# A change to a kernel

A Trainium2 kernel in raw Bass. Each change is traced through the code before it is run; then its result is given, and at the end why.

## The inputs

From the reference program:

~~~python
kernel_name = 'mk_sandwich_d1_jaxref_r8_60c4e7'
~~~

The reference program's inputs, by name, type and shape:

~~~text
L0_attn_x: float32 [2, 1024, 128]
L0_attn_Wq: float32 [128, 1024]
L0_attn_Wk: float32 [128, 1024]
L0_attn_Wv: float32 [128, 1024]
L0_attn_Wo: float32 [1024, 128]
L0_attn_bo: float32 [128]
L0_attn_rel_pos_bias: float32 [16, 128]
L0_ffn_Wfc_s: float32 [128, 512]
L0_ffn_bfc_s: float32 [512]
L0_ffn_Wproj_s: float32 [512, 128]
L0_ffn_bproj_s: float32 [128]
L0_ffn_Wr: float32 [128, 8]
L0_ffn_Wfc: float32 [8, 128, 512]
L0_ffn_bfc: float32 [8, 512]
L0_ffn_Wproj: float32 [8, 512, 128]
L0_ffn_bproj: float32 [8, 128]
~~~

## The kernel

This version passes the check below. Parts that the changes do not touch are left out, as marked.

~~~python
from contextlib import ExitStack
import concourse.bass as bass
from concourse import mybir
def transformer_block(
    nc: bass.Bass,
    x: bass.AP,
    Wqk: bass.AP,
    Wv: bass.AP,
    Wo2: bass.AP,
    bo: bass.AP,
    rel_steps: bass.AP,
    layer_bias: bass.AP,
# ... lines 13 to 18 left out
):
# ... lines 20 to 24 left out
    P = 128
    B, T, D = x.shape
    H = rel_steps.shape[1]
    HD = Wv.shape[1]
    DH = HD // H
    PAIRS = H // 2
    NB = B * T // P
    QB = T // P
    HI_BY_ACT = 3
    S = B * QB
    CH = 4
    W = CH * P
    NC = QB // CH
# ... lines 38 to 41 left out
    NCH = NB // CH
# ... lines 43 to 48 left out
    assert (P, D, DH, B, NC) == (128, 128, 64, 2, 2)
    LAG_PE = 2
    LAG_ACT = 2
    LAG_DVE = 2
    GROUPS = [1 if i < CH else 2 for i in range(QB)]
    G_UNIT = sum(GROUPS)
    G_HEAD = B * G_UNIT
    def group_of(s, g):
        return (s // QB) * G_UNIT + sum(GROUPS[: s % QB]) + g
    PV_SLOT = {}
# ... lines 59 to 98 stand in the diff
            found.append((h - 1, True, *slots[s + S]))
        if s in slots and odd is not False:
            found.append((h, False, *slots[s]))
        return found
    v_dram = nc.dram_tensor("v_scratch", (B * T, HD), f32, kind="Internal").ap()
    inv_dram = nc.dram_tensor("inv_scratch", (B * NC, W), f32, kind="Internal").ap()
    gate_dram = nc.dram_tensor("gate_scratch", (E, B * T), f32, kind="Internal").ap()
    ctx = ExitStack()
    with ctx:
        def sb(name, shape, dt=f32):
            return ctx.enter_context(nc.sbuf_tensor(name, shape, dt))
# ... lines 110 to 113 left out
        x_sb = sb("x_sb", [P, NB, D])
        normed = sb("normed", [P, NB, D])
        acc = sb("acc", [P, NB, D])
        nT_hi = sb("nT_hi", [P, B * T], f32r)
        nT_lo = sb("nT_lo", [P, B * T], f32r)
        wqk = sb("wqk", [P, H, 2 * DH])
# ... lines 120 to 122 left out
        wo = sb("wo", [P, PAIRS, D])
        far = sb("far", [P, H])
        bias_all = sb("bias_all", [P, H, 2 * P])
        bias_b = [sb(f"bias_{b}", [P, T]) for b in range(B)]
        q_hl = [sb(f"q_hl{b}", [P, T], f32r) for b in range(B)]
        k_hl = [sb(f"k_hl{b}", [P, 2, T], f32r) for b in range(B)]
        v_raw = [sb(f"v_raw{b}", [P, QB, DH]) for b in range(B)]
        v_hl = [sb(f"v_hl{b}", [P, QB, 2 * DH], f32r) for b in range(B)]
# ... lines 131 to 137 stand in the diff
                for b in range(B)]
        inv_all = [[sb(f"inv_all{b}{c}", [P, W]) for c in range(NC)] for b in range(B)]
        row_min = sb("row_min", [P, S])
        row_sum = sb("row_sum", [P, S])
        row_inv = sb("row_inv", [P, S])
        ident = sb("ident", [P, P])
        bo_all = sb("bo_all", [P, D])
# ... lines 145 to 160 left out
        hidden = [[probs[2 * i + k // 2][:, (k % 2) * W:(k % 2 + 1) * W] for k in range(HB)] for i in range(2)]
# ... lines 162 to 169 left out
        first = sb("first", [P, NB])
# ... lines 171 to 173 left out
                     for i in range(2)]
        gated = [o_pair[0][c] for c in range(2)]
        acc_T = acc[:].rearrange("p t d -> p (t d)")
        offset = sb("offset", [P, NB])
        shift = sb("shift", [P, NB])
        score_ps = pb("score_ps", [P, 2 * T])
        trans_ps = [pb(f"trans_ps{r}", [P, W]) for r in range(2)]
# ... lines 181 to 188 stand in the diff
        def scores_of(i):
            return score_ps[:, i * W:(i + 1) * W] if i < CH else score_ps[:, (i % 2) * T + scores_at(i):(i % 2 + 1) * T]
        def scores_before(i):
            banks_of = lambda j: {j} if j < CH else {2 * (j % 2), 2 * (j % 2) + 1}
            return max(j for j in range(i - QB, i) if banks_of(j % QB) & banks_of(i)) + 1
        act_passed = sem("act_passed")
        dve_passed = sem("dve_passed")
        pool_passed = sem("pool_passed")
        x_loaded = [sem(f"x_loaded{c}") for c in range(NCH)]
# ... lines 198 to 230 left out
        qk_psum = sem("qk_psum")
        qk_hi = sem("qk_hi")
        qk_lo = sem("qk_lo")
        q_copied = [sem(f"q_copied{b}") for b in range(B)]
        acc_added = sem("acc_added")
# ... lines 236 to 251 left out
        inv_psum = sem("inv_psum")
        inv_evac = sem("inv_evac")
        inv_loaded = [[sem(f"inv_loaded{b}{c}") for c in range(NC)] for b in range(B)]
        qk_raw_ready = sem("qk_raw_ready")
# ... lines 256 to 286 left out
        def _(sp):
            def load_x(c):
                sp.dma_start(x_sb[:, CH * c:CH * (c + 1), :],
                             x_blocks[:, CH * c:CH * (c + 1), :]).then_inc(x_loaded[c], 16)
            load_x(0)
            load_x(1)
            sp.dma_start(wqk[:], Wqk).then_inc(wqk_loaded, 16)
            load_x(2)
            load_x(3)
            sp.dma_start(bias_all[:, 0:1, :], rel_steps[:, 0:1, :]).then_inc(bias_loaded[0], 16)
            sp.dma_start(bias_all[:, 1:H, :], rel_steps[:, 1:H, :]).then_inc(bias_loaded[1], 16)
            sp.dma_start(wo[:], Wo2).then_inc(wo_loaded, 16)
# ... lines 299 to 307 left out
            def place_q(h, b):
                sp.wait_ge(qk_lo, h * (2 * B) + 2 * b + 2)
                for part in range(2):
                    sp.dma_start(q_hl[b][part * DH:(part + 1) * DH, :].bitcast(f32),
                                 k_hl[b][0:DH, part, :].bitcast(f32)).then_inc(q_copied[b], 16)
            def place_k(h, b):
                sp.wait_ge(q_copied[b], h * 32 + 32)
                sp.dma_start(k_hl[b][0:DH, :, :].bitcast(f32), k_hl[b][DH:P, :, :].bitcast(f32))\
                  .then_inc(k_copied[b], 16)
            def store_inv(h, b, c):
                sp.wait_ge(inv_evac, h * (B * NC) + b * NC + c + 1)
                if not (isinstance(h, int) and h == 0):
                    sp.sem_inc(sp_passed, 1)
                    sp.wait_ge(inv_loaded[b][c], h * 16)
                sp.dma_start(bass.AP(inv_dram.tensor, (b * NC + c) * W, [[P, CH], [1, P]]),
                             inv_row[:, b * NC + c, :]).then_inc(inv_stored[b][c], 16)
            def load_inv(h, b, c, m, odd):
                if not odd and b == 0 and not (isinstance(h, int) and h == 0):
                    sp.wait_ge(o_ready, (m - 1) * (B * NC) + (c + 1 if c == 0 else B * NC))
                    sp.sem_inc(sp_passed, 1)
                sp.wait_ge(inv_stored[b][c], h * 16 + 16)
                sp.dma_start(inv_all[b][c][half_of(odd), :],
                             bass.AP(inv_dram.tensor, (b * NC + c) * W, [[0, DH], [1, W]])).then_inc(inv_loaded[b][c], 16)
            def iteration(h, m, odd):
                first, last = isinstance(h, int) and h == 0, isinstance(h, int) and h == H - 1
                if not first:
                    load_inv(h - 1, 1, 0, m, not odd)
# ... lines 335 to 340 stand in the diff
                if not first:
                    load_inv(h - 1, 1, 1, m, not odd)
                if not last:
                    sp.wait_ge(v_ready, h * B + 1)
                    load_v(h + 1, 0)
                store_inv(h, 0, 0)
                load_inv(h, 0, 0, m, odd)
                if not last:
                    place_q(h + 1, 0)
                store_inv(h, 0, 1)
                if not last:
                    place_k(h + 1, 0)
                load_inv(h, 0, 1, m, odd)
                store_inv(h, 1, 0)
            for t in range(NB):
                store_v(t)
                if t == 5:
                    place_q(0, 0)
                if t == 7:
                    place_k(0, 0)
# ... lines 361 to 367 stand in the diff
            def load_expert(i, wf, wp):
                sp.dma_start(wfc_raw[i], wf).then_inc(moe_w_loaded[i], 16)
                sp.dma_start(wproj_raw[i], wp).then_inc(moe_w_loaded[i], 16)
            sp.wait_ge(v_ready, (H - 1) * B + 1)
            sp.wait_ge(min_ready, (H - 1) * S + QB)
            load_expert(0, Wfc_s, Wproj_s.rearrange("(k p) n -> p k n", p=P))
            sp.wait_ge(v_ready, H * B)
            sp.wait_ge(min_ready, H * S)
# ... lines 376 to 382 left out
            def load_gates(e, i):
                if not (isinstance(e, int) and e <= 2):
# ... lines 385 to 389 left out
            for j in range(CH):
                sp.dma_start(bass.AP(gate_dram.tensor, j * P, [[B * T, E], [W, NCH], [1, P]]),
# ... lines 392 to 395 left out
            with sp.Fori(3, NE - 1, 2) as e:
# ... lines 397 to 405 left out
        def _(pool):
# ... lines 407 to 409 left out
                ins.then_inc(pool_done, 1)
                pool.wait_ge(pool_done, own[0])
            then_wait(pool.memset(ident[:], 0.0))
            pool.affine_select(out=ident[:], in_=ident[:], compare_op=ALU.not_equal, fill=1.0, base=0,
                               pattern=[[-1, P]], channel_multiplier=1).then_inc(ident_ready, 1)
            def root(n, lo, hi):
# ... lines 416 to 422 stand in the diff
                pool.wait_ge(wqk_hi_done, h + 1)
                pool.sem_inc(pool_passed, 1)
                pool.tensor_tensor(wqk_lo, wqk[:, h, :], wqk_hi, ALU.subtract).then_inc(wqk_ready, 1)
            def shape_bias(h):
                then_wait(pool.tensor_scalar(bias_all[:, h, :], bias_all[:, h, :], far[:, h:h + 1], SCALE,
                                             ALU.subtract, ALU.mult))
# ... lines 429 to 434 left out
            def zero_pads():
                for c in range(NC):
                    for part in (pT_hi, pT_lo):
                        zero = part[c][:, CH * c + CH - 1, (CH - 2) * P:(CH - 1) * P]
                        pool.tensor_scalar(zero, ident[:], 0.0, None, ALU.mult).then_inc(zeros_ready, 1)
# ... lines 440 to 445 left out
                pool.tensor_tensor(v_hl[b][:, :, DH:2 * DH], v_raw[b][:], v_hl[b][:, :, 0:DH],
                                   ALU.subtract).then_inc(v_ready, 1)
            def split_qk(h, b, half):
                n = h * (2 * B) + 2 * b + half
                cols = slice(half * W, (half + 1) * W)
                pool.wait_ge(qk_raw_ready, n + 1)
# ... lines 452 to 461 stand in the diff
                pair = o_pair[b][c][:]
                pool.wait_ge(o_copied, u + 1)
                pool.sem_inc(pool_passed, 1)
                pool.wait_ge(o_kept, u + 1)
                pool.sem_inc(pool_passed, 1)
                pool.tensor_tensor(pair, pair, kept[b][c], ALU.add).then_inc(o_added, 1)
                pool.wait_ge(inv_loaded[b][c], m * 32)
                pool.sem_inc(pool_passed, 1)
                pool.wait_ge(o_added, n + 1)
# ... lines 471 to 484 stand in the diff
                for _, _, b, c in own_and_carried(NORM_SLOT, s, h, odd):
                    normalise_pair(m, b, c)
                if s == 1:
                    if carried:
                        pool.wait_ge(min_ready, h * S)
                    take_bias(h, 1)
                if s == 5:
                    if carried:
                        pool.wait_ge(oT_psum, h * (B * NC))
                    split_v(h, 1)
                if s == 0 and not carried:
                    pool.wait_ge(bias_loaded[1], 16)
                    then_wait(pool.tensor_copy(far[:, 1:H], bias_all[:, 1:H, 0]))
                elif not carried:
                    shape_bias(s)
                if s in (2, QB - 1) and not carried:
                    b = s // (QB - 1)
                    pool.wait_ge(bo_loaded, 16)
                    pool.tensor_copy(acc[:, QB * b:QB * (b + 1), :],
                                     bo_all[:].unsqueeze(1).broadcast_to([P, QB, D])).then_inc(acc_started, 1)
                if s == QB and not last:
                    pool.wait_ge(min_ready, h * S + QB)
# ... lines 507 to 517 left out
            pool.wait_ge(wqk_scaled, 1)
            split_wqk(0)
            pool.memset(bias_b[1][:, 0:T - 2 * P], 0.0).then_inc(far_zeroed, 1)
            split_qk(0, 0, 0)
            split_qk(0, 0, 1)
            zero_pads()
            pool.wait_ge(bias_loaded[0], 16)
# ... lines 525 to 535 stand in the diff
                    pool.wait_ge(fc_psum, (e - 1) * (NCH * HB))
                pool.sem_inc(pool_passed, 1)
                pool.tensor_copy(wfc_hi[i], wfc_raw[i]).then_inc(wfc_hi_done, 1)
                pool.wait_ge(wfc_hi_done, e + 1)
                pool.tensor_tensor(wfc_lo[i], wfc_raw[i], wfc_hi[i], ALU.subtract).then_inc(wfc_ready, 1)
            def split_wproj(e, i):
                if not (isinstance(e, int) and e < 2):
# ... lines 543 to 547 left out
            def add_expert(e, c):
                pool.wait_ge(gated_ready, e * NCH + c + 1)
                if not (isinstance(e, int) and e == 1):
                    pool.wait_ge(moe_added, (e - 2) * NCH + c + 1)
                cols = slice(c * W, (c + 1) * W)
                pool.sem_inc(pool_passed, 1)
                pool.tensor_tensor(acc_T[:, cols], acc_T[:, cols], gated[c % 2][:], ALU.add).then_inc(moe_added, 1)
# ... lines 555 to 564 left out
            normalise_pair(PAIRS, 1, 0)
            pool.wait_ge(oT_psum, H * B * NC - 1)
            split_wfc(0, 0)
            root(2, 0, QB)
            normalise_pair(PAIRS, 1, 1)
# ... lines 570 to 575 left out
            with pool.Fori(2, NE - 2, 2) as e:
# ... lines 577 to 586 left out
        def _(act):
            act.dma_start(wv[:], Wv).then_inc(wv_loaded, 16)
            act.dma_start(bo_all[:], bass.AP(bo.tensor, 0, [[0, P], [1, D]])).then_inc(bo_loaded, 16)
            def nT_evac(n, c):
                act.wait_ge(nT_psum, n * NCH + c + 1)
                act.activation(nT_hi[:, c * W:(c + 1) * W], trans_ps[c % 2][:], ACT.Copy)\
# ... lines 593 to 601 stand in the diff
                    act.wait_ge(v_stored[t % 4], 16 * (t // 4))
                act.activation(probs[t % 4][:, 0:W], banks[(2 * t) % 4], ACT.Copy).then_inc(v_evac_act, 1)
            act.wait_ge(ident_ready, 1)
            act.activation(warm[:], ident[:, 0:1], ACT.Exp)
            act.wait_ge(wv_loaded, 16)
            act.activation(wv_hi, wv[:], ACT.Copy).then_inc(wv_hi_done, 1)
# ... lines 608 to 610 left out
            act.activation(wqk[:, :, 0:DH], wqk[:, :, 0:DH], ACT.Copy, scale=SCALE).then_inc(wqk_scaled, 1)
            copy_v(0)
            copy_v(1)
            nT_evac(0, 2)
            copy_v(2)
            copy_v(3)
            nT_evac(0, 3)
            evacuate_qk(0, 0, 0)
            copy_v(4)
            copy_v(5)
# ... lines 621 to 626 stand in the diff
                    act.wait_ge(v_stored[s], 16 * (NB // 4))
                act.wait_ge(min_ready, h * S + s + 1)
                act.activation(probs[s % 4][:, 0:n], scores_of(s % QB)[:, 0:n], ACT.Exp,
                               bias=row_min[:, s:s + 1], scale=-1.0,
                               accum_out=row_sum[:, s:s + 1]).then_inc(probs_ready, 1)
            def split_hi(h, s, at):
                b, i = divmod(s, QB)
                c, q = divmod(i, CH)
                u = h * (B * NC) + b * NC + c
                used = not (isinstance(u, int) and u < NC)
                if c == 0 and q == 0 and used:
                    act.wait_ge(oT_psum, u - (NC - 1))
                for g in range(GROUPS[i]):
                    if c and used and (q == 0 or g):
                        if g and q == CH - 1:
                            act.wait_ge(oT_psum, u - (NC - 1))
                        else:
                            act.wait_ge(far_used, (h * B + b - 1) * CH + (q + 2 if g else 1))
                    k = group_of(s, g)
                    m = min(CH, i + 1 - CH * g)
                    act.wait_ge(pT_psum, h * G_HEAD + k + 1)
# ... lines 648 to 654 stand in the diff
            def copy_other(h, b, c, j0, j1, m, odd):
                if j1 < CH * (c + 1):
                    return
                if not odd and b == 0 and not (isinstance(h, int) and h == 0):
                    act.wait_ge(wo_psum, (m - 1) * (B * NC) + (NC if c == 0 else B * NC))
# ... lines 660 to 670 stand in the diff
                elif carried:
                    split_hi(h - 1, s - LAG_ACT + S, s)
                for n, before, *part in own_and_carried(PV_SLOT, s, h):
                    copy_other(n, *part, m, odd != before)
                exp(h, s)
                for part in qk_at(h, s, last):
                    evacuate_qk(*part)
# ... lines 678 to 684 stand in the diff
                    act.activation(normed[:, t, :], x_sb[:, t, :], ACT.Identity, bias=offset[:, t:t + 1],
                                   scale=rstd[:, t:t + 1]).then_inc(moe_in_ready, 1)
            for s in range(S, TAIL):
                if s - LAG_ACT < S:
                    split_hi(H - 1, s - LAG_ACT, s)
                if s in PV_SLOT:
# ... lines 691 to 697 stand in the diff
            def hidden_units(e, c):
                def high(k):
                    act.wait_ge(hidden_ready, e * (NCH * HB) + c * HB + k + 1)
                    if k == 0 and not (isinstance(e, int) and e == 0 and c < 2):
                        act.wait_ge(moe_psum, e * NCH + c - 1)
                    act.sem_inc(act_passed, 1)
                    act.activation(hidden_hi[c % 2][k], hidden[c % 2][k], ACT.Copy).then_inc(hidden_hi_act, 1)
                for k in range(HB):
                    act.wait_ge(fc_psum, e * (NCH * HB) + c * HB + k + 1)
                    if not (isinstance(e, int) and e == 0 and c < 2):
# ... lines 708 to 723 left out
            with act.Fori(1, NE) as e:
# ... lines 725 to 734 left out
        def _(dve):
# ... lines 736 to 740 left out
            def moments(src, lo, hi, first=0):
                for t in range(lo, hi):
                    last = dve.bn_stats(stats[:, t, :], src[:, t - first, :])
                then_wait(last)
                for t in range(lo, hi):
                    last = dve.bn_aggr(mv[:, t, :], stats[:, t, :])
                then_wait(last)
                dve.tensor_scalar(var_eps[:, lo:hi], mv[:, lo:hi, 1], EPS, None, ALU.add).then_inc(var_ready, 1)
# ... lines 749 to 754 left out
            def normalise(dst, src, lo, hi, first=0):
                for t in range(lo, hi):
                    last = dve.tensor_scalar(dst[:, t, :], src[:, t - first, :], mv[:, t, 0:1], rstd[:, t:t + 1],
                                             ALU.subtract, ALU.mult)
                return last
            def nT_evac(n, c):
                dve.wait_ge(nT_hi_ready, n * NCH + c + 1)
                dve.tensor_tensor(nT_lo[:, c * W:(c + 1) * W], trans_ps[c % 2][:],
                                  nT_hi[:, c * W:(c + 1) * W], ALU.subtract).then_inc(nT_ready, 1)
            def copy_v(t):
# ... lines 765 to 767 left out
                dve.tensor_copy(probs[t % 4][:, W:2 * W], banks[(2 * t + 1) % 4]).then_inc(v_evac_dve, 1)
            for c in range(NCH):
                dve.wait_ge(x_loaded[c], 16)
                moments(x_sb, CH * c, CH * (c + 1))
                inverse_std(0, CH * c, CH * (c + 1))
                normalise(normed, x_sb, CH * c, CH * (c + 1)).then_inc(normed_ready, 1)
# ... lines 774 to 786 left out
            def row_minimum(h, s):
# ... lines 788 to 790 left out
                dve.wait_ge(scores_ready, h * S + s + 1)
                if i == 0:
                    dve.wait_ge(bias_ready, h * B + b + 1)
                    if isinstance(h, int) and h == 0:
# ... lines 795 to 799 left out
            def split_lo(h, s):
                b, i = divmod(s, QB)
                c, q = divmod(i, CH)
                for g in range(GROUPS[i]):
# ... lines 804 to 806 left out
                    dve.wait_ge(pT_hi_ready, h * G_HEAD + k + 1)
                    dve.tensor_tensor(pT_lo[c][dst], trans_ps[k % 2][:, 0:m * P].rearrange("p (m q) -> p m q", q=P),
                                      pT_hi[c][dst], ALU.subtract).then_inc(pT_ready, 1)
            def invert_sums(h, b, c):
                u = h * (B * NC) + b * NC + c
                rows = slice(QB * b + CH * c, QB * b + CH * (c + 1))
                if not (isinstance(h, int) and h == 0):
                    dve.wait_ge(inv_evac, u - B * NC + 1)
                    dve.sem_inc(dve_passed, 1)
                dve.wait_ge(probs_ready, h * S + QB * b + CH * c + CH)
                dve.reciprocal(row_inv[:, rows], row_sum[:, rows]).then_inc(inv_ready, 1)
            def keep_half(h, b, c, j0, j1, m, odd):
                if j1 < CH * (c + 1):
                    return
                if not odd and (b, c) == (0, 0) and not (isinstance(h, int) and h == 0):
# ... lines 822 to 826 left out
            def add_pair(m, b, c):
                n = (m - 1) * (B * NC) + b * NC + c
                if isinstance(n, int) and n == 0:
                    dve.wait_ge(acc_started, B)
                dve.wait_ge(wo_psum, n + 1)
                blocks = acc[:, QB * b + CH * c:QB * b + CH * (c + 1), :]
                dve.sem_inc(dve_passed, 1)
                dve.tensor_tensor(blocks, shared_ps[:].rearrange("p (t d) -> p t d", d=D), blocks, ALU.add)\
                   .then_inc(acc_added, 1)
            def slot(h, s, carried, last, m, odd):
                row_minimum(h, s)
                if s >= LAG_DVE:
                    split_lo(h, s - LAG_DVE)
                elif carried:
                    split_lo(h - 1, s - LAG_DVE + S)
                for n, before, *part in own_and_carried(PV_SLOT, s, h):
                    keep_half(n, *part, m, odd != before)
                for n, _, b, c in own_and_carried(INV_SLOT, s, h):
                    invert_sums(n, b, c)
                for _, _, b, c in own_and_carried(WO_SLOT, s, h, odd):
                    add_pair(m, b, c)
# ... lines 848 to 857 stand in the diff
                                                    scalar=rstd[:, t:t + 1], in1=x_sb[:, t, :],
                                                    op0=ALU.mult, op1=ALU.add)
                then_wait(last)
                moments(x_sb, lo, hi)
            def scale_and_offset(n, lo, hi):
                inverse_std(n, lo, hi)
                dve.scalar_tensor_tensor(out=offset[:, lo:hi], in0=mv[:, lo:hi, 0], scalar=-1.0,
                                         in1=rstd[:, lo:hi], op0=ALU.mult, op1=ALU.mult).then_inc(offset_ready, 1)
            for s in range(S, TAIL):
                if s - LAG_DVE < S:
                    split_lo(H - 1, s - LAG_DVE)
                if s in PV_SLOT:
# ... lines 870 to 882 stand in the diff
            for c in range(NC):
                nT_evac(1, c)
            add_normed(1)
            scale_and_offset(2, QB, NB)
            def split_hidden(e, c):
                for k in range(HB):
                    raw, hi, lo = (a[c % 2][k] for a in (hidden, hidden_hi, hidden_lo))
                    if k == 0 and not (isinstance(e, int) and e == 0 and c < 2):
# ... lines 891 to 900 left out
            def gate_expert(e, c, i):
                cols = slice(c * W, (c + 1) * W)
                bias = layer_bias_T[:, bass.ds(NE * HB + e, 1)]
                dve.wait_ge(moe_psum, e * NCH + c + 1)
                if isinstance(e, int) and e == 0:
                    dve.tensor_scalar(acc_T[:, cols], trans_ps[c % 2][:], bias, None, ALU.add)\
# ... lines 907 to 910 left out
                if not (isinstance(e, int) and e == 1 and c < 2):
                    dve.wait_ge(moe_added, (e - 1) * NCH + c - 1)
                dve.sem_inc(dve_passed, 1)
                dve.scalar_tensor_tensor(out=gated[c % 2][:], in0=trans_ps[c % 2][:], scalar=bias,
                                         in1=gate_rows[i][:, cols], op0=ALU.add, op1=ALU.mult)\
# ... lines 916 to 933 left out
            for i in range(2):
# ... lines 935 to 937 left out
                then_wait(dve.tensor_reduce(first[:], pick[i], AX, ALU.max))
                then_wait(dve.tensor_tensor(pick[i], pick[i], each(first[:]), ALU.is_equal))
# ... lines 940 to 943 left out
            then_wait(dve.tensor_tensor(first[:], top[0][:], top[1][:], ALU.add))
            then_wait(dve.reciprocal(first[:], first[:]))
            for i in range(2):
                then_wait(dve.tensor_tensor(top[i][:], top[i][:], first[:], ALU.mult))
# ... lines 948 to 957 left out
            for t in range(NB):
                dve.tensor_scalar(x_sb[:, t, :], x_sb[:, t, :], shift[:, t:t + 1], None, ALU.subtract)
# ... lines 960 to 967 left out
            with dve.Fori(2, NE - 2, 2) as e:
                expert(e, 0, e - 1)
                expert(e + 1, 1, e)
            def out_moments(c):
                dve.wait_ge(moe_out_psum, c + 1)
                moments(moe_out[c].rearrange("p (t d) -> p t d", d=D), CH * c, CH * (c + 1), CH * c)
            def add_x(c):
                lo, hi = CH * c, CH * (c + 1)
                dve.wait_ge(out_normed, c + 1)
                dve.tensor_tensor(normed[:, lo:hi, :], normed[:, lo:hi, :], x_sb[:, lo:hi, :], ALU.add)\
# ... lines 978 to 995 left out
        def _(pe):
# ... lines 997 to 1000 left out
            def transposes(n, c):
# ... lines 1002 to 1007 left out
                for j in range(CH):
                    last = pe.transpose(trans_ps[c % 2][:, j * P:(j + 1) * P], normed[:, CH * c + j, :], ident[:])
                last.then_inc(nT_psum, 1)
            def project_qk(h, b, half):
                pe.wait_ge(wqk_ready, h + 1)
                cols = slice(b * T + half * W, b * T + (half + 1) * W)
                three(shared_ps[:], wqk_hi, wqk_lo, nT_hi[:, cols], nT_lo[:, cols]).then_inc(qk_psum, 1)
            pe.wait_ge(ident_ready, 1)
            def values_of_all(t):
# ... lines 1017 to 1020 left out
                for half in range(2):
                    if t >= 2:
                        pe.wait_ge(v_evac_act if half == 0 else v_evac_dve, t - 1)
                    cols, rows = slice(half * W, (half + 1) * W), slice(t * P, (t + 1) * P)
                    three(banks[(2 * t + half) % 4], nT_hi[:, rows], nT_lo[:, rows],
                          wv_hi[:, cols], wv_lo[:, cols]).then_inc(v_psum, 1)
# ... lines 1027 to 1030 left out
                if t % 2:
                    transposes(0, 2 + t // 2)
            project_qk(0, 0, 0)
            values_of_all(4)
            values_of_all(5)
            pe.wait_ge(qk_raw_ready, 1)
            project_qk(0, 0, 1)
# ... lines 1038 to 1059 stand in the diff
                    pe.wait_ge(k_copied[b], h * 16 + 16)
                if not (isinstance(h, int) and h == 0 and s < CH):
                    pe.wait_ge(probs_ready, h * S + s - i + scores_before(i))
                q = q_hl[b][:, i * P:(i + 1) * P]
                n = P * max(i + 1, 2)
                at = 0
                for end in [n] if n <= W else [W - scores_at(i), n]:
                    for part in range(2):
                        last = pe.matmul(scores_of(i)[:, at:end], q, k_hl[b][:, part, at:end],
# ... lines 1069 to 1078 stand in the diff
                if g == 0:
                    pe.wait_ge(probs_ready, h * S + s + 1)
                if not (isinstance(h, int) and h == 0 and k < 2):
# ... lines 1082 to 1088 stand in the diff
                last.then_inc(pT_psum, 1)
            def values(h, b, c, j0, j1):
                u = h * (B * NC) + b * NC + c
                nk = CH * (c + 1)
                if j0 == 0:
                    pe.wait_ge(pT_ready, h * G_HEAD + group_of(QB * b + CH * c + CH - 1, c) + 1)
                    if c == 0:
                        pe.wait_ge(v_ready, h * B + b + 1)
                    if isinstance(u, int) and u == 0:
# ... lines 1098 to 1101 left out
                for j in range(j0, j1):
                    q0 = min(max(0, j - CH * c), CH - 2) * P
                    for part in (pT_hi, pT_lo):
                        last = pe.matmul(out_ps[:, q0:W], v_hl[b][:, j, :], part[c][:, j, q0:W],
                                         start=j == 0 and part is pT_hi, stop=j == nk - 1 and part is pT_lo)
# ... lines 1107 to 1110 left out
            def project_out(m, b, c, j0, j1):
                if isinstance(m, int) and m == 1 and (b, c, j0) == (0, 0, 0):
                    pe.wait_ge(wo_loaded, 16)
                if j0 == 0:
                    pe.wait_ge(o_ready, (m - 1) * (B * NC) + b * NC + c + 1)
                for j in range(j0, j1):
                    last = pe.matmul(shared_ps[:, j * P:(j + 1) * P], o_pair[b][c][:, j * P:(j + 1) * P],
                                     wo[:, m - 1, :], start=True, stop=True)
                if j1 == CH:
                    last.then_inc(wo_psum, 1)
            def fillers(h, s, last, m, odd):
                pieces = []
# ... lines 1123 to 1132 stand in the diff
                pieces = fillers(h, s, last, m, odd)
                n, t = (h, s - LAG_PE) if s >= LAG_PE else (h - 1, s - LAG_PE + S)
                if s >= LAG_PE or carried:
                    for g in range(GROUPS[t % QB]):
                        transpose_probs(n, t, g, own_and_carried(TURN_SLOT, s, h))
                        if pieces:
                            pieces.pop(0)()
                for piece in pieces:
                    piece()
            def iteration(h, m, odd):
                for s in range(S):
# ... lines 1144 to 1150 stand in the diff
                        transpose_probs(H - 1, s - LAG_PE, g)
                if s in PV_SLOT:
# ... lines 1153 to 1159 stand in the diff
            def logits():
                pe.wait_ge(wr_ready, 1)
                pe.wait_ge(nT_ready, 2 * NCH)
                for t in range(NB):
                    for part in (nT_hi, nT_lo):
                        last = pe.matmul(out_ps[:, 2 * E * t:2 * E * t + 4 * DH], part[:, t * P:(t + 1) * P],
                                         wqk_hl[:], start=part is nT_hi, stop=part is nT_lo)
                last.then_inc(logit_psum, 1)
            def hidden_units(e, c, i):
                for k in range(HB):
                    if not (isinstance(e, int) and e == 0 and c == 0):
                        pe.wait_ge(hidden_ready, e * (NCH * HB) + (c - 1) * HB + k + 1)
                    ws, ts = slice(k * P, (k + 1) * P), slice(c * W, (c + 1) * W)
                    three(banks[k], wfc_hi[i][:, ws], wfc_lo[i][:, ws], nT_hi[:, ts], nT_lo[:, ts])\
                        .then_inc(fc_psum, 1)
            def second_layer(e, c, i):
# ... lines 1176 to 1178 left out
                if not (isinstance(e, int) and e == 0 and c < 2):
                    pe.wait_ge(gated_ready, e * NCH + c - 1)
                for k in range(HB):
                    last = three(trans_ps[c % 2][:], wproj_hi[i][:, k, :], wproj_lo[i][:, k, :],
# ... lines 1183 to 1192 left out
            def transpose_gates():
                pe.wait_ge(gate_ready, 1)
                for c in range(NCH):
                    last = pe.transpose(out_ps[0:CH * E, c * P:(c + 1) * P],
                                        gate[:, CH * c:CH * (c + 1), :].rearrange("p j e -> p (j e)"), ident[:])
# ... lines 1198 to 1200 left out
            pe.wait_ge(acc_added, PAIRS * B * NC)
# ... lines 1202 to 1215 left out
            with pe.Fori(1, NE - 2, 2) as e:
                expert(e, 1, e - 1)
                expert(e + 1, 0, e)
            def transpose_out(c):
                pe.wait_ge(moe_added, (NE - 2) * NCH + c + 1)
                for j in range(CH):
                    t = CH * c + j
                    last = pe.transpose(moe_out[c][:, j * P:(j + 1) * P],
                                        acc_T[:, t * P:(t + 1) * P], ident[:])
# ... lines 1225 to 1239 left out
def kernel(**inputs):
# ... lines 1241 to 1245 left out
    g = {k.replace("L0_attn_", "").replace("L0_ffn_", ""): _np.asarray(v)
         for k, v in inputs.items()}
# ... lines 1248 to 1257 left out
    for name in _INS:
        a = _np.ascontiguousarray(g[name])
        arrays[f"in_{name}"] = a
        args.append(nc.dram_tensor(f"in_{name}", a.shape, _mybir.dt.from_np(a.dtype), kind="ExternalInput").ap())
    shape = g["x"].shape
    args.append(nc.dram_tensor("out_0", shape, _mybir.dt.float32, kind="ExternalOutput").ap())
# ... lines 1264 to 1266 left out
~~~

## The check

Each version is built for the chip and then run in the instruction-level simulator with its race detector on. The run must end, and the outputs must be finite and agree with the reference within bounds. A version can fail by a data race, a semaphore race, a deadlock, NaN or inf, wrong values, a read of memory that it has not written, or a refusal by the build. The simulator fills memory that was never written with NaN and refuses most reads of bytes that still belong to an earlier tile.

## Change 1, to the kernel above

~~~diff
--- before.py
+++ after.py
@@ -59,40 +59,33 @@
     WO_SLOT = {}
     PV0 = [7, 8, 9, 9]
     PV1 = [11, 11, 12, 12, 12, 13, 13, 13]
-    WO = [12, 16]
+    WO = [12, 18]
     NORM = [10, 14]
     INV = [4, 8]
-    TURN = [6, 10]
+    TURN = [7, 11]
     NORM_SLOT = {QB * b + NORM[c]: (b, c) for b in range(B) for c in range(NC)}
     TURN_SLOT = {QB * b + TURN[c]: (b, c) for b in range(B) for c in range(NC)}
     INV_SLOT = {QB * b + INV[c]: (b, c) for b in range(B) for c in range(NC)}
-    QK = [2, 3]
+    QK = [0, 1]
     for _b in range(B):
         for _c, _pv in enumerate((PV0, PV1)):
             for _s in sorted(set(_pv)):
                 PV_SLOT[QB * _b + _s] = (_b, _c, _pv.index(_s), len(_pv) - _pv[::-1].index(_s))
             WO_SLOT[QB * _b + WO[_c]] = (_b, _c)
     QK_SLOT = {QB * b + QK[half]: (1, b, half) for b in range(B) for half in range(NC)}
-    FIRST_QK = {0: (0, 1, 0), 1: (0, 1, 1)}
     def qk_at(h, s, last):
-        first = FIRST_QK if isinstance(h, int) and h == 0 else {}
-        return [] if last else [(h + n, b, half) for n, b, half in ([first[s]] if s in first else [])
-                                + ([QK_SLOT[s]] if s in QK_SLOT else [])]
+        return [(h + QK_SLOT[s][0], *QK_SLOT[s][1:])] if s in QK_SLOT and not last else []
     TAIL = max(WO_SLOT) + 1
-    def shared_uses(odd, first=False):
-        wo = [(t % S, "wo", 0, b, c) for t, (b, c) in WO_SLOT.items() if (t < S) == odd and not first]
-        uses = sorted([(t, "qk", n, b, half) for t, (n, b, half) in QK_SLOT.items()] + wo
-                      + [(t, "qk", n, b, half) for t, (n, b, half) in FIRST_QK.items() if first])
-        assert len({u[0] for u in uses}) == len(uses)
-        return uses
+    def shared_uses(h):
+        qk = [(s, "qk", h + n, b, half) for s, (n, b, half) in QK_SLOT.items() if h < H - 1]
+        wo = [(t % S, "wo", (h + 1) // 2 - 1, b, c) for t, (b, c) in WO_SLOT.items() if (t < S) == (h % 2 == 1) and h > 0]
+        assert len({u[0] for u in qk + wo}) == len(qk + wo)
+        return sorted(qk + wo)
     def half_of(odd):
         return slice(DH, P) if odd else slice(0, DH)
-    def in_order(engine, iteration):
-        iteration(0, 0, False)
-        with engine.Fori(1, PAIRS) as m:
-            iteration(m * 2 - 1, m, True)
-            iteration(m * 2, m, False)
-        iteration(H - 1, PAIRS, True)
+    def in_order(iteration):
+        for h in range(H):
+            iteration(h, (h + 1) // 2, h % 2 == 1)
     def own_and_carried(slots, s, h, odd=None):
         found = []
         if s + S in slots and not (isinstance(h, int) and h == 0) and odd is not True:
@@ -131,7 +124,8 @@
         probs = [sb(f"probs{r}", [P, T]) for r in range(4)]
         pT_hi = [sb(f"pT_hi{c}", [P, CH * (c + 1), W], f32r) for c in range(NC)]
         pT_lo = [sb(f"pT_lo{c}", [P, CH * (c + 1), W], f32r) for c in range(NC)]
-        qk_raw = [sb(f"qk_raw{i}", [P, W]) for i in range(NC)]
+        qk_raw = [[x_sb[:, (b * NC + k) * CH:(b * NC + k + 1) * CH, :].rearrange("p t d -> p (t d)") for k in range(NC)]
+                  for b in range(B)]
         o_pair = [[sb(f"o_pair{b}{c}", [P, W]) for c in range(NC)] for b in range(B)]
         inv_row = sb("inv_row", [CH, B * NC, P])
         kept = [[normed[:, (b * NC + c) * CH:(b * NC + c + 1) * CH, :].rearrange("p t d -> p (t d)") for c in range(NC)]
@@ -181,8 +175,8 @@
         out_ps = pb("out_ps", [P, W])
         shared_ps = pb("shared_ps", [P, W])
         banks = [score_ps[:, r * W:(r + 1) * W] for r in range(4)]
-        def turned(bank):
-            return trans_ps[bank][0:CH, P:2 * P]
+        def turned(bank, m):
+            return trans_ps[bank][0:CH, m * P:(m + 1) * P]
         moe_out = [shared_ps[:], out_ps[:], banks[0], banks[1]]
         def scores_at(i):
             return P if i == CH else 0
@@ -335,6 +329,9 @@
                     sp.wait_ge(v_ready, h * B)
                 load_v(h, 1)
                 place_q(h, 1)
+                if last:
+                    for c in range(NCH):
+                        load_x(c)
                 if not first:
                     store_inv(h - 1, 1, 1)
                 place_k(h, 1)
@@ -361,7 +358,7 @@
             for r in range(4):
                 sp.wait_ge(v_stored[r], 16 * (NB // 4))
             load_v(0, 0)
-            in_order(sp, iteration)
+            in_order(iteration)
             load_inv(H - 1, 1, 0, PAIRS, True)
             store_inv(H - 1, 1, 1)
             load_inv(H - 1, 1, 1, PAIRS, True)
@@ -416,7 +413,7 @@
                 pool.wait_ge(var_ready, norms_to(n, lo))
                 pool.tensor_tensor(rstd[:, lo:hi], var_eps[:, lo:hi], minus_half[:, lo:hi], ALU.pow).then_inc(root_ready, 1)
             def split_wqk(h):
-                if not (isinstance(h, int) and h < 2):
+                if h:
                     pool.wait_ge(qk_psum, h * (2 * B))
                 pool.sem_inc(pool_passed, 1)
                 pool.tensor_copy(wqk_hi, wqk[:, h, :]).then_inc(wqk_hi_done, 1)
@@ -452,10 +449,10 @@
                 if not (isinstance(h, int) and h == 0):
                     pool.wait_ge(scores_ready, h * S + QB * b + QB - S)
                 pool.sem_inc(pool_passed, 1)
-                pool.tensor_copy(k_hl[b][:, 0, cols], qk_raw[half][:]).then_inc(qk_hi, 1)
+                pool.tensor_copy(k_hl[b][:, 0, cols], qk_raw[b][half]).then_inc(qk_hi, 1)
                 pool.wait_ge(qk_hi, n + 1)
                 pool.sem_inc(pool_passed, 1)
-                pool.tensor_tensor(k_hl[b][:, 1, cols], qk_raw[half][:], k_hl[b][:, 0, cols],
+                pool.tensor_tensor(k_hl[b][:, 1, cols], qk_raw[b][half], k_hl[b][:, 0, cols],
                                    ALU.subtract).then_inc(qk_lo, 1)
             def normalise_pair(m, b, c):
                 n, u = (m - 1) * (B * NC) + b * NC + c, (m * 2 - 1) * (B * NC) + b * NC + c
@@ -471,14 +468,11 @@
                 pool.sem_inc(pool_passed, 1)
                 pool.tensor_tensor(pair, pair, inv_all[b][c][:], ALU.mult).then_inc(o_ready, 1)
             def slot(h, s, carried, last, m, odd):
-                if s == 0 and carried and not last:
-                    split_wqk(h + 1)
                 if s == 0:
                     for half in range(NC):
                         split_qk(h, 1, half)
-                if s == 1 and not carried:
-                    pool.wait_ge(qk_psum, 2 * B)
-                    split_wqk(1)
+                if s == 10 and h + 2 < H:
+                    split_wqk(h + 2)
                 if s == QB and not last:
                     for half in range(NC):
                         split_qk(h + 1, 0, half)
@@ -525,11 +519,12 @@
             then_wait(pool.tensor_copy(far[:, 0:1], bias_all[:, 0:1, 0]))
             shape_bias(0)
             take_bias(0, 0)
+            split_wqk(1)
             split_v(0, 0)
             def iteration(h, m, odd):
                 for s in range(S):
                     slot(h, s, not (isinstance(h, int) and h == 0), isinstance(h, int) and h == H - 1, m, odd)
-            in_order(pool, iteration)
+            in_order(iteration)
             def split_wfc(e, i):
                 pool.wait_ge(moe_w_loaded[i], (e - i) * 16 + 32)
                 if not (isinstance(e, int) and e < 2):
@@ -593,9 +588,9 @@
                    .then_inc(nT_hi_ready, 1)
             def evacuate_qk(h, b, half):
                 act.wait_ge(qk_psum, h * (2 * B) + 2 * b + half + 1)
-                if not (isinstance(h, int) and h == 0 and b == 0):
-                    act.wait_ge(qk_lo, h * (2 * B) + 2 * b + half + 1 - NC)
-                act.activation(qk_raw[half][:], shared_ps[:], ACT.Copy).then_inc(qk_raw_ready, 1)
+                if h:
+                    act.wait_ge(qk_lo, (h - 1) * (2 * B) + 2 * b + half + 1)
+                act.activation(qk_raw[b][half], shared_ps[:], ACT.Copy).then_inc(qk_raw_ready, 1)
             def copy_v(t):
                 act.wait_ge(v_psum, 2 * t + 1)
                 if t >= 4:
@@ -621,6 +616,8 @@
             evacuate_qk(0, 0, 1)
             for t in range(6, NB):
                 copy_v(t)
+            evacuate_qk(0, 1, 0)
+            evacuate_qk(0, 1, 1)
             def exp(h, s):
                 n = P * (s % QB + 1)
                 if isinstance(h, int) and h == 0 and s < 4:
@@ -648,7 +645,7 @@
                     if g == GROUPS[i] - 1 and at < S:
                         for n, _, ib, ic in own_and_carried(TURN_SLOT, at, h if at == s + LAG_ACT else h + 1):
                             act.sem_inc(act_passed, 1)
-                            copy_inv(n, ib, ic, k % 2)
+                            copy_inv(n, ib, ic, k % 2, m)
                     act.activation(pT_hi[c][:, CH * g:CH * g + m, q * P:(q + 1) * P],
                                    trans_ps[k % 2][:, 0:m * P].rearrange("p (m q) -> p m q", q=P),
                                    ACT.Copy).then_inc(pT_hi_ready, 1)
@@ -660,11 +657,11 @@
                     act.sem_inc(act_passed, 1)
                 act.wait_ge(oT_psum, h * (B * NC) + b * NC + c + 1)
                 act.activation(o_pair[b][c][half_of(odd), :], out_ps[half_of(not odd), :], ACT.Copy).then_inc(o_copied, 1)
-            def copy_inv(h, b, c, bank):
+            def copy_inv(h, b, c, bank, m):
                 if not (isinstance(h, int) and h == 0):
                     act.wait_ge(inv_stored[b][c], h * 16)
                     act.sem_inc(act_passed, 1)
-                act.activation(inv_row[:, b * NC + c, :], turned(bank), ACT.Copy).then_inc(inv_evac, 1)
+                act.activation(inv_row[:, b * NC + c, :], turned(bank, m), ACT.Copy).then_inc(inv_evac, 1)
             def slot(h, s, carried, last, m, odd):
                 if s >= LAG_ACT:
                     split_hi(h, s - LAG_ACT, s)
@@ -678,7 +675,7 @@
             def iteration(h, m, odd):
                 for s in range(S):
                     slot(h, s, not (isinstance(h, int) and h == 0), isinstance(h, int) and h == H - 1, m, odd)
-            in_order(act, iteration)
+            in_order(iteration)
             def normalise_moe_in(b):
                 act.wait_ge(offset_ready, b + 1)
                 for t in range(QB * b, QB * (b + 1)):
@@ -691,7 +688,7 @@
                     copy_other(H - 1, *PV_SLOT[s], PAIRS, True)
                 if s == max(TURN_SLOT):
                     act.wait_ge(inv_psum, 1)
-                    copy_inv(H - 1, *TURN_SLOT[s], G_HEAD % 2)
+                    copy_inv(H - 1, *TURN_SLOT[s], G_HEAD % 2, 0)
             normalise_moe_in(0)
             for c in range(NC):
                 nT_evac(1, c)
@@ -848,10 +845,12 @@
             def iteration(h, m, odd):
                 for s in range(S):
                     slot(h, s, not (isinstance(h, int) and h == 0), isinstance(h, int) and h == H - 1, m, odd)
-            in_order(dve, iteration)
+            in_order(iteration)
             def add_normed(b):
                 lo, hi = QB * b, QB * (b + 1)
                 inverse_std(1, lo, hi)
+                for c in range(NC):
+                    dve.wait_ge(x_loaded[NC * b + c], 32)
                 dve.tensor_tensor(shift[:, lo:hi], mv[:, lo:hi, 0], rstd[:, lo:hi], ALU.mult)
                 for t in range(lo, hi):
                     last = dve.scalar_tensor_tensor(out=x_sb[:, t, :], in0=acc[:, t, :],
@@ -870,13 +869,13 @@
                     keep_half(H - 1, *PV_SLOT[s], PAIRS, True)
                 if s in INV_SLOT:
                     invert_sums(H - 1, *INV_SLOT[s])
-                if s == S + LAG_DVE - 1:
-                    dve.wait_ge(acc_added, (PAIRS - 1) * B * NC + NC)
-                    moments(acc, 0, QB)
                 if s in WO_SLOT:
                     if s == max(WO_SLOT):
                         add_normed(0)
                     add_pair(PAIRS, *WO_SLOT[s])
+                    if WO_SLOT[s] == (0, NC - 1):
+                        dve.wait_ge(acc_added, (PAIRS - 1) * B * NC + NC)
+                        moments(acc, 0, QB)
             scale_and_offset(2, 0, QB)
             dve.wait_ge(acc_added, PAIRS * B * NC)
             moments(acc, QB, NB)
@@ -1038,22 +1037,19 @@
             for t in range(6, NB):
                 values_of_all(t)
             pe.wait_ge(nT_ready, NCH)
-            def wait_shared(h, s, last, m, odd):
-                uses = [u for u in shared_uses(odd, isinstance(h, int) and h == 0) if u[0] < s and not (last and u[2] > 0)
-                        and not (isinstance(h, int) and h == 0 and u[1] == "wo")]
-                if uses:
-                    _, kind, n, b, part = uses[-1]
-                    n = h + n
-                elif isinstance(h, int) and h == 0:
-                    pe.wait_ge(qk_raw_ready, NC)
+            for half in range(NC):
+                pe.wait_ge(qk_raw_ready, NC + half)
+                project_qk(0, 1, half)
+            def wait_shared(h, s):
+                uses = [u for u in shared_uses(h) if u[0] < s] or (shared_uses(h - 1) if h else [])
+                if not uses:
+                    pe.wait_ge(qk_raw_ready, 2 * B)
                     return
-                else:
-                    _, kind, n, b, part = shared_uses(not odd)[-1]
-                    n = h - 1 + n
+                _, kind, n, b, part = uses[-1]
                 if kind == "qk":
                     pe.wait_ge(qk_raw_ready, n * (2 * B) + 2 * b + part + 1)
                 else:
-                    pe.wait_ge(acc_added, (m - 1) * (B * NC) + b * NC + part + 1)
+                    pe.wait_ge(acc_added, n * (B * NC) + b * NC + part + 1)
             def scores(h, s):
                 b, i = divmod(s, QB)
                 if i == 0:
@@ -1069,10 +1065,10 @@
                                          start=part == 0, stop=part == 1)
                     at = end
                 last.then_inc(scores_ready, 1)
-            def turn_inv(h, b, c, bank):
+            def turn_inv(h, b, c, bank, m):
                 pe.wait_ge(inv_ready, h * (B * NC) + b * NC + c + 1)
                 t = QB * b + CH * c
-                return pe.transpose(turned(bank), row_inv[:, t:t + CH], ident[:])
+                return pe.transpose(turned(bank, m), row_inv[:, t:t + CH], ident[:])
             def transpose_probs(h, s, g, turns=()):
                 i = s % QB
                 k = group_of(s, g)
@@ -1082,7 +1078,7 @@
                     pe.wait_ge(pT_ready, h * G_HEAD + k - 1)
                 if g == GROUPS[i] - 1:
                     for n, _, b, c in turns:
-                        turn_inv(n, b, c, k % 2)
+                        turn_inv(n, b, c, k % 2, min(CH, i + 1 - CH * g))
                 for j in range(CH * g, min(CH * (g + 1), i + 1)):
                     o = (j - CH * g) * P
                     last = pe.transpose(trans_ps[k % 2][:, o:o + P], probs[s % 4][:, j * P:(j + 1) * P], ident[:])
@@ -1123,10 +1119,10 @@
                 for n, _, b, c, j0, j1 in own_and_carried(PV_SLOT, s, h):
                     pieces += [lambda n=n, b=b, c=c, j=j: values(n, b, c, j, j + 1) for j in range(j0, j1)]
                 for _, _, b, c in own_and_carried(WO_SLOT, s, h, odd):
-                    pieces.append(lambda b=b, c=c: (wait_shared(h, s, last, m, odd), project_out(m, b, c, 0, 2)))
+                    pieces.append(lambda b=b, c=c: (wait_shared(h, s), project_out(m, b, c, 0, 2)))
                     pieces.append(lambda b=b, c=c: project_out(m, b, c, 2, CH))
                 for part in qk_at(h, s, last):
-                    pieces.append(lambda part=part: (wait_shared(h, s, last, m, odd), project_qk(*part)))
+                    pieces.append(lambda part=part: (wait_shared(h, s), project_qk(*part)))
                 return pieces
             def slot(h, s, carried, last, m, odd):
                 scores(h, s)
@@ -1144,7 +1140,7 @@
                     slot(h, s, not (isinstance(h, int) and h == 0), isinstance(h, int) and h == H - 1, m, odd)
             for r in range(2):
                 pe.wait_ge((v_evac_act, v_evac_dve)[r], NB)
-            in_order(pe, iteration)
+            in_order(iteration)
             for s in range(S, TAIL):
                 if s - LAG_PE < S:
                     for g in range(GROUPS[(s - LAG_PE) % QB]):
@@ -1153,7 +1149,7 @@
                     values(H - 1, *PV_SLOT[s])
                 if s == max(TURN_SLOT):
                     pe.wait_ge(pT_ready, H * G_HEAD - 1)
-                    turn_inv(H - 1, *TURN_SLOT[s], G_HEAD % 2).then_inc(inv_psum, 1)
+                    turn_inv(H - 1, *TURN_SLOT[s], G_HEAD % 2, 0).then_inc(inv_psum, 1)
                 if s in WO_SLOT:
                     pe.wait_ge(acc_added, (PAIRS - 1) * B * NC + WO_SLOT[s][0] * NC + WO_SLOT[s][1])
                     project_out(PAIRS, *WO_SLOT[s], 0, CH)
~~~

### Trace

1. Hunks in order.
- Schedule: `WO` [12,16] to [12,18]; `TURN` [6,10] to [7,11]; `QK` [2,3] to [0,1]; `FIRST_QK` gone; `shared_uses` keyed on head; `in_order` becomes a Python loop.
- `qk_raw` becomes four views of `x_sb`. `turned` takes a column block m.
- SP: reload of x in the last head.
- Pool: `split_wqk` moves to slot 10 with h+2, and `split_wqk(1)` to the prologue.
- ACT: new `qk_lo` wait, two prologue evacuations, `copy_inv` with m.
- DVE: `x_loaded` ≥ 32 waits; tail moments moved.
- PE: prologue `project_qk(0,1,half)`, new `wait_shared`, `turn_inv` with m.

2. Numbers. NC=2 and CH=4 give QB=8, T=1024, S=16, NB=16, NCH=4. `values_of_all` has two W-wide halves, so HD=1024 and H=16. WO_SLOT: 12→(0,0), 18→(0,1), 20→(1,0), 26→(1,1). TURN: 7, 11, 15, 19. QK: 0, 1, 8, 9. TAIL=27. Modulo 16, odd heads use wo slot 12 and even heads 2, 4, 10. None meets 0, 1, 8, 9, so the assertion holds.

3. Does `wait_shared` name the previous user of shared_ps? h=0, s=0: no use, so `qk_raw_ready` ≥ 4, the four prologue evacuations. s=1: 5. s=8: 6. s=9: 7. h=1, s=0: the last use of head 0 is (9,qk,1,1,1), so 8. h=1, s=12: 12. h=2, s=0: (12,wo,0,0,0), so acc_added ≥ 1. s=2: qk_raw_ready ≥ 14. s=4: acc_added ≥ 2. s=8: ≥ 3. s=10 follows qk at 9. h=15, s=12: falls to head 14, (10,wo,6,1,1), so acc_added ≥ 28, all of pair 7. Each is the immediately preceding use.

4. Does the prologue projection of b=1 have its inputs? `pe.wait_ge(nT_ready, NCH)` stands before it and wqk_ready ≥ 1 is waited. Its waits are qk_raw_ready ≥ 2 and ≥ 3. ACT issues `evacuate_qk(0,0,1)`, then copy_v up to 15, then the two b=1 evacuations. PE issued all values first, so ACT is not held by the later projection. This ends with qk_psum=4.

5. Can wqk_hi be overwritten too soon, or too late? `split_wqk(1)` waits qk_psum ≥ 4, met by step 4; Pool has already done `split_qk(0,0,*)`, which SP's place_q at t=5 needs. In head h, slot 10, `split_wqk(h+2)` waits qk_psum ≥ 4(h+2), met by PE slot 9. PE slot 0 of head h+1 wants wqk_ready ≥ h+3, given by that split. The last is h=13, producing head 15. PE slot 9 depends on ACT slot 8 and on acc_added from slot 4, whose normalise is Pool slot 2: no cycle with Pool slot 10.

6. Is qk_raw protected now? ACT for head h+1 waits qk_lo ≥ 4h+2b+half+1. The order of qk_lo is (h,0,0),(h,0,1),(h,1,0),(h,1,1): Pool slot 8 of h-1, then slot 0 of h. At slot 0 ACT needs 4h+1, produced a head earlier; at slot 8 it needs 4h+3, produced at Pool slot 0. The wait names exactly the previous reader of that view.

7. Do these writes hit x_sb while DVE still reads it? View [b][k] is blocks 4(2b+k) onward, one load chunk. A projection of that chunk needs its nT, which needs `normalise(...).then_inc(normed_ready, 1)`, after the statistics. Chunk 1 is covered because values 4 and 5 precede `project_qk(0,0,1)`; values_of_all's nT wait itself is in left-out lines. The b=1 views come after nT_ready 4.

8. Is the residual restored? For h=15 SP passes `place_q(15,1)` at qk_lo ≥ 64, the last split of all; no reader or writer of qk_raw remains. The four loads then raise x_loaded[c] from 16 to 32. The first DVE wait at 16 is causally before. The Trainium skill says only the full count means data landed; `add_normed` waits 32 for chunks 2b and 2b+1, the blocks it reads. This closes both the stale-data and shared-semaphore questions.

9. Does the turned block fit? Slot 7 transposes s=5: i=5, g=1, m=2. Slot 11: s=9, i=1, m=2. Slots 15 and 19→3 also give m=2. Columns 256:384 lie beyond the written 0:256 and within 512. In ACT `m = min(CH, i + 1 - CH * g)` gives the same 2, with `at == s+LAG_ACT` choosing the same head. PE writes after pT_ready frees bank k%2; ACT reads after pT_psum, and DVE only after pT_hi_ready. The bank never has two engines at once.

10. Tail turn, slot 19: G_HEAD=24, bank 0, block 0. pT_ready ≥ H*24-1 frees group 22, bank 0's last. inv_ready for (1,1) comes from DVE slot 16. ACT waits inv_psum.

11. Do the later wo slots race with o_pair reuse? For even h, ACT at slot 9 waits wo_psum ≥ 4(m-1)+2, from PE slot 2; at slot 13 ≥ 4m, from PE slot 10. Writes to o_pair[1] come at slots 17 and 21, behind the second wait. NORM slots 2 and 6 precede wo at 4 and 10. SP's `store_inv(h-1,1,1)` now needs slot 3, still before Pool slot 6 and scores slot 8. place_q(h+1,0) needs Pool slot 8, and load_inv for normalise 14 follows it: no loop.

12. Tail of DVE: at 18 add_pair(0,1), then acc_added ≥ 4(PAIRS-1)+2 and moments of blocks 0–7. PE's project_out at 18 needs o_ready of slot 14 and acc_added of slot 12, nothing from Pool's tail. So a root placed before `normalise_pair(PAIRS,1,0)` is still fed. At 26 add_normed(0) precedes add_pair(1,1), feeding Pool's root(2) before its last normalise. The exact place of root(1) is left out.

13. Unrolling: does an integer m change anything? add_pair with n=0 now waits acc_started ≥ 2, raised in head 0 slots 2 and 7. project_out for m=1 waits wo_loaded, an early DMA. own_and_carried and m=(h+1)//2 match the old loop. All five in_order calls and all changed signatures agree.

14. Weighing. No fault appears. The riskiest access is qk_raw inside x_sb: closed by the qk_lo wait per view, by SP's qk_lo ≥ 64 before the reload, and by x_loaded ≥ 32 before the residual. What remains is any left-out alias of the old qk_raw. The forecast is that the version will pass.

Verdict before the run: it passes the check (chance of passing: 87 in 100).

### Result

The version passed the check. It also gave the right result on a Trainium2 chip.

## Why change 1 passed

A near version deadlocked:

~~~text
DeadlockException: Deadlock detected!
simulate(): machine quiescent with 29 timeline(s) still parked — deadlock:
  core 0 I-12470: parked on SemWait { wait: SyncWait { sync_type: semaphore, id: 150, ant_name: Some("acc_added"), wait_mode: sem_ge_imm, wait_value: Some(30), wait_reg: None }, receive_overhead_ns: 12 }
  core 0 I-2070: parked on SemWait { wait: SyncWait { sync_type: semaphore, id: 115, ant_name: Some("var_ready"), wait_mode: sem_ge_imm, wait_value: Some(5), wait_reg: None }, receive_overhead_ns: 35 }
[cut]
~~~

From that version to this one:

~~~diff
--- before.py
+++ after.py
@@ -870,11 +870,11 @@
                 if s in INV_SLOT:
                     invert_sums(H - 1, *INV_SLOT[s])
-                if s == S + LAG_DVE - 1:
-                    dve.wait_ge(acc_added, (PAIRS - 1) * B * NC + NC)
-                    moments(acc, 0, QB)
                 if s in WO_SLOT:
                     if s == max(WO_SLOT):
                         add_normed(0)
                     add_pair(PAIRS, *WO_SLOT[s])
+                    if WO_SLOT[s] == (0, NC - 1):
+                        dve.wait_ge(acc_added, (PAIRS - 1) * B * NC + NC)
+                        moments(acc, 0, QB)
             scale_and_offset(2, 0, QB)
             dve.wait_ge(acc_added, PAIRS * B * NC)
~~~

The easiest place to break was the DVE tail. `WO` moves from `[12, 16]` to `[12, 18]`, so the last head's `add_pair` for (0,1) runs at slot 18. The near version left `moments(acc, 0, QB)` under `if s == S + LAG_DVE - 1`, which is slot 17. It stood behind `dve.wait_ge(acc_added, (PAIRS - 1) * B * NC + NC)`, that is 7·4+2 = 30.

Before that point `acc_added` reaches 28 from the first seven pairs and 29 from slot 12. Only `add_pair` increments it in the printed code, and the thirtieth increment is DVE's own, one slot later in its in-order stream. DVE would wait for itself.

The message shows `acc_added` parked at 30. The other wait, `var_ready` at 5, fits a Pool root starved of the fifth `moments`, after the four from the x chunks; that link is likely, since the message names no engine.

This version places wait and moments after `add_pair`, under `if WO_SLOT[s] == (0, NC - 1)`, so 30 is issued first. In the passing kernel (0,1) stood at slot 16, ahead of slot 17. The rule comes from the code and message: an in-order stream must not wait for an increment it issues later.

The trace in hindsight. The forecast was right. Step 12 decided it: it puts `add_pair(0,1)` at 18 before the wait for 4(PAIRS-1)+2 = 30. It did not say that the old slot 17 would have hung DVE.

Step 3's thresholds 4, 5, 6, 7, 8, 12, 14 and 28 hold, as do step 8's 64, step 9's m=2 in all four turns and step 10's group 22.

Step 7 rested on a left-out nT wait, step 12 on the unseen place of `root(1)`, and step 14 left open an unseen use of the old `qk_raw`. The simulator's pass shows none of these fails there, and the right result on the chip agrees for the run made.

To carry over. When a schedule table moves a semaphore's increment to a later slot, recount every wait fixed to a slot number on the same in-order engine, the tail loop included, and check that the increment it needs is issued before it.
